# A change to a kernel

A Trainium2 kernel in raw Bass. Each change is traced through the code before it is run; then its result is given, and at the end why.

## The inputs

From the reference program:

~~~python
kernel_name = 'mk_hybrid_d1_jaxref_r8_b0eea7'
~~~

The reference program's inputs, by name, type and shape:

~~~text
L0_attn_a_x: float32 [4, 1024, 128]
L0_attn_a_Wv: float32 [128, 256]
L0_attn_a_bv: float32 [256]
L0_attn_a_Wg: float32 [128, 256]
L0_attn_a_bg: float32 [256]
L0_attn_a_Win: float32 [128, 128]
L0_attn_a_bin_: float32 [128]
L0_attn_a_Wout: float32 [256, 128]
L0_attn_a_bout: float32 [128]
L0_attn_a_g_qq: float32 [128]
L0_attn_a_b_qq: float32 [128]
L0_attn_a_g_qk: float32 [128]
L0_attn_a_b_qk: float32 [128]
L0_attn_a_g_lq: float32 [128]
L0_attn_a_b_lq: float32 [128]
L0_attn_a_g_lk: float32 [128]
L0_attn_a_b_lk: float32 [128]
L0_attn_b_q_w: float32 [16, 64, 128]
L0_attn_b_q_b: float32 [16, 1, 64]
L0_attn_b_k_w: float32 [16, 64, 128]
L0_attn_b_k_b: float32 [16, 1, 64]
L0_attn_b_v_w: float32 [16, 64, 128]
L0_attn_b_v_b: float32 [16, 1, 64]
L0_attn_b_l_w: float32 [128, 1024]
L0_attn_b_l_b: float32 [1, 128]
L0_ffn_Wr: float32 [128, 8]
L0_ffn_W1: float32 [8, 128, 512]
L0_ffn_b1: float32 [8, 512]
L0_ffn_W2: float32 [8, 512, 128]
L0_ffn_b2: float32 [8, 128]
~~~

## The kernel

This version passes the check below. Parts that the changes do not touch are left out, as marked.

~~~python
from contextlib import ExitStack
import concourse.bass as bass
from concourse import mybir
F32 = mybir.dt.float32
F32R = mybir.dt.float32r
BF16 = mybir.dt.bfloat16
U32 = mybir.dt.uint32
I32 = mybir.dt.int32
ALU = mybir.AluOpType
ACT = mybir.ActivationFunctionType
X_AXIS = mybir.AxisListType.X
P = 128
B = 4
S = 1024
T = S // P
HALF = 512
GROUP = 32
INNER = 256
EH = INNER // P
E = 8
CAP = int(S / E * 1.25)
HID = 512
HC = HID // P
SLOTS = E * CAP
ST = SLOTS // P
HEADS = 16
HD = 64
PAIRS = HEADS // 2
EPS = 1e-5
NEWTON = 3
SKIPPED = float(4 * B * SLOTS)
WQ, WQ2, WK, WV = 0, P, 2 * P, 3 * P
def bass_hybrid(nc, x, wv, bv, wg, win, wout, bout, cols_a, wr, w1, b1, w2, b2, wqkv, bqk, bvv, wl, bl, out):
    with ExitStack() as keep:
        def sb(name, shape, dt=F32, stack=keep):
            return stack.enter_context(nc.sbuf_tensor(name, shape, dt))
        def sem(name):
            return keep.enter_context(nc.semaphore(name))
        bank = keep.enter_context(nc.psum_tensor("bank", [P, 8, HALF], F32))
# ... lines 40 to 57 left out
        before = sb("before", [P, P], BF16)
# ... lines 59 to 68 left out
        xslots = nc.dram_tensor("xslots", [B * SLOTS, P], F32, kind="Internal").ap()
        yslots = nc.dram_tensor("yslots", [B * SLOTS, P], F32, kind="Internal").ap()
# ... lines 71 to 97 left out
        c_dup = [sem("c_dup0"), sem("c_dup1")]
        c_proj, c_hi, c_pev = (sem(n) for n in ("c_proj", "c_hi", "c_pev"))
        c_low, c_high, c_phalf, g_half = sem("c_low"), sem("c_high"), sem("c_phalf"), sem("g_half")
        c_qk, c_max, c_exp, c_vs, c_av = (sem(n) for n in ("c_qk", "c_max", "c_exp", "c_vs", "c_av"))
        c_ctx, c_out, c_res = sem("c_ctx"), sem("c_out"), sem("c_res")
# ... lines 103 to 109 left out
        def hold(engine, s, value):
            engine.wait_ge(s, value)
            engine.sem_inc(waits, 1)
        class Steps:
            def __init__(self, engine, s):
                self.engine, self.sem, self.n = engine, s, 0
            def wait(self):
                self.engine.wait_ge(self.sem, self.n)
            def done(self, ins):
                self.n = self.n + 1
                ins.then_inc(self.sem, 1)
            def then(self, ins):
                self.done(ins)
                self.wait()
# ... lines 124 to 131 left out
        LN_ROUTE, LN_MAIN = 0, 5
        def norms_vector(v, step, norms, m=None):
            def row_tile(b, t):
                return xres[:, bass.ds(b * T + t, 1), :].rearrange("p a c -> p (a c)")
# ... lines 136 to 161 left out
        def bias_vector(v, step, n, b, bias):
            xb = xres[:, bass.ds(b * T, T), :]
            v.wait_ge(ln_xhat, (n + 1) * T)
            step.done(nc.vector.tensor_tensor(xb, xb, bias[:].unsqueeze(1).to_broadcast([P, T, P]), ALU.add))
        def xT_scalar(a, n):
            for h in range(2):
                c = slice(h * HALF, (h + 1) * HALF)
                a.wait_ge(ln_tr, 2 * n + h + 1)
                nc.scalar.activation(xT[:, c], bank[:, LN_MAIN + h, :], ACT.Copy).then_inc(ln_xT, 1)
                a.wait_ge(ln_xT, 2 * n + h + 1)
                nc.scalar.activation(xT_hi[:, c], xT[:, c], ACT.Copy).then_inc(ln_hi, 1)
        def xT_lo_vector(v, n):
            for h in range(2):
                c = slice(h * HALF, (h + 1) * HALF)
                v.wait_ge(ln_hi, n + h + 2)
                nc.vector.tensor_tensor(xT_lo[:, c], xT[:, c], xT_hi[:, c].bitcast(F32), ALU.subtract).then_inc(ln_lo, 1)
        def ln_tensor(pe, n, xh, bk):
            for t in range(T):
                pe.wait_ge(ln_xhat, n * T + t + 1)
                ins = nc.tensor.transpose(bank[:, bk + t // 4, (t % 4) * P:(t % 4 + 1) * P], xh[:, t, :], ident[:])
                if t % 4 == 3:
                    ins.then_inc(ln_tr, 1)
        def ln_scalar(a, n, dst, bk):
            for h in range(2):
                a.wait_ge(ln_tr, 2 * n + h + 1)
                nc.scalar.activation(dst[:, h * HALF:(h + 1) * HALF], bank[:, bk + h, :], ACT.Copy).then_inc(ln_xT, 1)
        def cols(i, n=P):
            return slice(i * n, (i + 1) * n)
        stage_f = keep
        def small(name, dt=F32):
            return sb(name, [P, T, E], dt, stack=stage_f)
# ... lines 193 to 211 left out
        THIRD_A, THIRD_C = 4, 1
        TR = [(2, 0, 4), (3, 4, 8), (4, 8, ST)]
        def over_e(t):
            return t.unsqueeze(2).to_broadcast([P, T, E])
        def logits_tensor(pe, m, n):
            pe.wait_ge(ln_xT, 2 * n + 2)
            for t in range(T):
                ins = nc.tensor.matmul(bank[:, 0, t * E:(t + 1) * E], xT_r[:, cols(t)], wr_sb[:], start=True, stop=True)
            ins.then_inc(f_lg, 1)
        def positions(pe, m):
            pe.wait_ge(f_m, m + 1)
            pos = bank[:, 1, 0:T * E].rearrange("p (t e) -> p t e", e=E)
            nc.tensor.matmul(bank[:, 1, 0:T * E], before[:], chosen[:].rearrange("p t e -> p (t e)"), start=True, stop=False)
            for t in range(T - 1):
                ins = nc.tensor.matmul(pos[:, t + 1:T, :], ones[:], chosen[:, t:t + 1, :].to_broadcast([P, T - 1 - t, E]),
                                       start=False, stop=(t == T - 2))
            ins.then_inc(f_pos, 1)
        def slots_tensor(pe, m, third):
            pe.wait_ge(f_ld, 16 * (m + 1))
            for bk, lo, hi in TR[:2] + [(third, *TR[2][1:])]:
                for i in range(lo, hi):
                    ins = nc.tensor.transpose(bank[:, bk, cols(i - lo)], slots_sb[:, i, :], ident[:])
                ins.then_inc(f_str, 1)
        def experts_tensor(pe, m, beside, residual=None):
            def up(e):
                if e >= 2:
                    pe.wait_ge(f_ha, E * m + e - 1)
                for c in range(HC):
                    ins = nc.tensor.matmul(bank[:, 2 + 2 * (e % 2) + c // 2, cols(c % 2, CAP)], w1_sb[:, e, cols(c)],
                                           xsT[:, cols(e, CAP)], start=True, stop=True)
                ins.then_inc(f_h, 1)
            def down(e):
                if e == 0 and residual:
                    pe.wait_ge(*residual)
                pe.wait_ge(f_ha, E * m + e + 1)
                if e >= 2:
                    pe.wait_ge(f_ya, E * m + e - 1)
                for c in range(HC):
                    ins = nc.tensor.matmul(bank[:, 6 + e % 2, 0:CAP], w2_sb[:, e, c, :], hT[:, e % 2, c, :],
                                           start=(c == 0), stop=(c == HC - 1))
                ins.then_inc(f_y, 1)
# ... lines 253 to 268 left out
            def beside(e):
                if e == 4:
                    ln_tensor(pe, n, xhat_r, LN_ROUTE)
                if e == 5:
                    logits_tensor(pe, m, n)
                if e == E:
                    positions(pe, m)
                    pe.wait_ge(f_ya, E * m - 1)
                    ln_tensor(pe, n + 1, xhat, LN_MAIN)
# ... lines 278 to 283 left out
        def first_norm_tensor(pe):
            def beside(e):
                if e == E:
                    pe.wait_ge(f_ya, E * B - 1)
                    for h in range(2):
                        pe.wait_ge(m_xhat, h + 1)
                        for t in range(4):
                            ins = nc.tensor.transpose(bank[:, LN_MAIN + h, t * P:(t + 1) * P], xhat[:, 4 * h + t, :], ident[:])
                        ins.then_inc(m_tr, 1)
            return beside
        def first_norm_scalar(a):
            def beside(e):
                if e == E:
                    for h in range(2):
                        c = slice(h * HALF, (h + 1) * HALF)
                        a.wait_ge(m_tr, h + 1)
                        nc.scalar.activation(xT[:, c], bank[:, LN_MAIN + h, :], ACT.Copy).then_inc(m_xT, 1)
            return beside
        def probs_scalar(a, m):
            a.wait_ge(f_sub, m + 1)
            nc.scalar.activation(ex[:], lg[:], ACT.Exp).then_inc(f_exp, 1)
        def behind_scalar(a, m, n, third, with_experts=True):
            def beside(e):
                if e == 4:
                    ln_scalar(a, n, xT_r, LN_ROUTE)
                if e == 5:
                    probs_scalar(a, m)
                if e == E:
                    xT_scalar(a, n + 1)
# ... lines 313 to 318 left out
        def slots_scalar(a, m, places):
            for i, (bk, lo, hi) in enumerate(places):
                a.wait_ge(f_str, 3 * m + i + 1)
                nc.scalar.activation(xsT[:, lo * P:hi * P], bank[:, bk, 0:(hi - lo) * P], ACT.Copy).then_inc(f_xs, 1)
        def experts_scalar(a, m, beside, kept_st=None):
            def hidden(e):
                if e >= 2:
                    a.wait_ge(f_y, E * m + e - 1)
                a.wait_ge(f_h, E * m + e + 1)
                for c in range(HC):
                    ins = nc.scalar.activation(hT[:, e % 2, c, :], bank[:, 2 + 2 * (e % 2) + c // 2, cols(c % 2, CAP)],
                                               ACT.Relu, bias=b1_sb[:, e * HC + c:e * HC + c + 1])
                ins.then_inc(f_ha, 1)
            def answer(e):
                a.wait_ge(f_y, E * m + e + 1)
                nc.scalar.activation(yT[:, cols(e, CAP)], bank[:, 6 + e % 2, 0:CAP], ACT.Identity,
                                     bias=b2_sb[:, e:e + 1]).then_inc(f_ya, 1)
# ... lines 336 to 387 left out
        ROUTE_STEPS = 4 + 5 + 1 + 5 + 3 + 4 + 3
        def norm_steps(rows):
            return rows * T + 5 + 3 * NEWTON
        def combine_tiles(v, step, m, b, k, tiles):
            if k == 0 and tiles[0] == 0:
                step.then(nc.vector.tensor_copy(wtok[:].rearrange("p k t -> p (k t)"),
                                                wtok_ring[:, bass.ds(b, 1), :].rearrange("p a c -> p (a c)")))
            if tiles[0] == 0:
                hold(v, f_ga[k], 16 * T * m)
            if k == 1 and tiles[0] == 0:
                hold(v, f_comb, 2 * T * m + T)
            for t in tiles:
                xr = xres[:, bass.ds(b * T + t, 1), :].rearrange("p a c -> p (a c)")
                nc.vector.scalar_tensor_tensor(out=xr, in0=yg[:, k, t, :], scalar=wtok[:, k, t:t + 1], in1=xr,
                                               op0=ALU.mult, op1=ALU.add).then_inc(f_comb, 1)
        def combine_vector(v, step, m, b):
            for k in range(2):
                combine_tiles(v, step, m, b, k, range(T))
            hold(v, f_comb, 2 * T * (m + 1))
        def scatter(p, m):
            hold(p, f_idx, m + 1)
            for k in range(2):
                for t in range(T):
                    nc.gpsimd.indirect_dma_start(out=xslots[:, :], out_offset=bass.IndirectOffsetOnAxis(ap=row_s[:, k, t:t + 1], axis=0),
                                                 in_=xhat_r[:, t, :], in_offset=None,
                                                 bounds_check=B * SLOTS - 1, oob_is_err=False).then_inc(f_sc, 16)
        def gather(p, step, m, b):
            hold(p, f_comb, 2 * T * m)
            step.then(nc.gpsimd.tensor_copy(row_g[:].rearrange("p k t -> p (k t)"),
                                            row_ring[:, bass.ds(b, 1), :].rearrange("p a c -> p (a c)")))
            hold(p, f_st, 16 * (m + 1))
            for k in range(2):
                for t in range(T):
                    nc.gpsimd.indirect_dma_start(out=yg[:, k, t, :], out_offset=None, in_=yslots[:, :],
                                                 in_offset=bass.IndirectOffsetOnAxis(ap=row_g[:, k, t:t + 1], axis=0),
                                                 bounds_check=B * SLOTS - 1, oob_is_err=False).then_inc(f_ga[k], 16)
        def load_slots(sp, m, b):
            hold(sp, f_st, 16 * m)
            hold(sp, f_sc, 256 * m)
            sp.dma_start(slots_sb[:], xslots[bass.ds(b * SLOTS, SLOTS), :].rearrange("(i p) c -> p i c", p=P)).then_inc(f_ld, 16)
        def store_slots(sp, m, b):
            hold(sp, f_ys, 3 * (m + 1))
            sp.dma_start(yslots[bass.ds(b * SLOTS, SLOTS), :].rearrange("(i p) c -> p i c", p=P), slots_sb[:]).then_inc(f_st, 16)
# ... lines 431 to 434 left out
        WG, WVA = P, P + INNER
# ... lines 436 to 448 left out
        V_BANK = [0, 1, 6, 7]
        KV_BANK = [6, 6, 7, 7, 4, 4, 5]
        def a_tensor(pe, r, n, with_experts=True):
# ... lines 452 to 460 left out
            for e in range(EH):
                c = slice(WG + e * P, WG + (e + 1) * P)
                for h in range(2):
                    x_hi, x_lo, o = xT_hi[:, cols(h, HALF)], xT_lo[:, cols(h, HALF)], bank[:, 4 - 2 * e + h, :]
                    nc.tensor.matmul(o, wa_hi[:, c], x_hi, start=True, stop=False)
                    nc.tensor.matmul(o, wa_lo[:, c], x_hi, start=False, stop=False)
# ... lines 467 to 526 left out
        def a_scalar(a, r):
            for h in range(2):
                a.wait_ge(a_xproj, 2 * r + h + 1)
                nc.scalar.activation(base[:, cols(h, HALF)], bank[:, 7 - h, :], ACT.Silu, bias=ca[:, 2:3]).then_inc(a_xs, 1)
            for e in range(EH):
                for h in range(2):
                    a.wait_ge(a_gproj, 4 * r + 2 * e + h + 1)
                    nc.scalar.activation(gateT[:, e, cols(h, HALF)], bank[:, 4 - 2 * e + h, :], ACT.Silu,
                                         bias=ca[:, e:e + 1]).then_inc(a_gs, 1)
            for k in range(4):
# ... lines 537 to 542 left out
            for h in range(2):
                a.wait_ge(a_u, 2 * r + h + 1)
                nc.scalar.activation(relu_m[:, cols(h, HALF)], relu_m[:, cols(h, HALF)], ACT.Square).then_inc(a_usq, 1)
        def a_vector(v, step, r, n, b):
            xT_lo_vector(v, n)
# ... lines 548 to 555 left out
            for h in range(2):
                v.wait_ge(a_sq, 2 * r + h + 1)
                nc.vector.scalar_tensor_tensor(
                    out=relu_m[:, cols(h, HALF)].rearrange("p (t c) -> p t c", c=P),
                    in0=bank[:, 2 + h, :].rearrange("p (t c) -> p t c", c=P), scalar=0.0,
                    in1=m_quad[:].unsqueeze(1).to_broadcast([P, 4, P]), op0=ALU.max, op1=ALU.mult).then_inc(a_u, 1)
            for h in range(2):
                v.wait_ge(a_sl, 2 * r + h + 1)
                step.done(nc.vector.tensor_tensor(
                    attnT[:, cols(h, HALF)].rearrange("p (t c) -> p t c", c=P),
                    bank[:, h, :].rearrange("p (t c) -> p t c", c=P),
                    m_lin[:].unsqueeze(1).to_broadcast([P, 4, P]), ALU.mult))
            step.wait()
            for h in range(2):
                v.wait_ge(a_usq, 2 * r + h + 1)
                nc.vector.tensor_tensor(attnT[:, cols(h, HALF)], relu_m[:, cols(h, HALF)], attnT[:, cols(h, HALF)],
                                        ALU.add).then_inc(a_at, 1)
            for t in range(1, T):
# ... lines 574 to 580 left out
            for e in range(EH):
                for h in range(2):
                    v.wait_ge(a_o, 4 * r + 2 * e + h + 1)
                    nc.vector.tensor_tensor(gateT[:, e, cols(h, HALF)], bank[:, (2 if e == 0 else 0) + h, :],
                                            gateT[:, e, cols(h, HALF)], ALU.mult).then_inc(a_gated, 1)
            for h in range(2):
                v.wait_ge(a_out, 2 * r + h + 1)
# ... lines 588 to 591 left out
        stage_c = ExitStack()
        qst = [sb(f"q{i}", [P, S], stack=stage_c) for i in range(2)]
        kst = [sb(f"k{i}", [P, S], stack=stage_c) for i in range(2)]
        kst2 = [sb(f"ks{i}", [P, S], stack=stage_c) for i in range(2)]
        vst = [sb(f"v{i}", [P, T, P], stack=stage_c) for i in range(2)]
        prob = [[sb(f"prob{i}{h}", [P, S], stack=stage_c) for h in range(2)] for i in range(3)]
# ... lines 598 to 603 left out
        SC = [(0, 1), (2, 3)]
        CX = (4, 5)
        PJ = (6, 7)
        FIRST_PJ = (7, 6, 5, 2, 4, 5)
        STEPS = PAIRS * T
        LAST = B * STEPS - 1
        NPAIRS = B * PAIRS
        def rows(h):
            return slice(h * HD, (h + 1) * HD)
        def chunks_of(b):
            out = {13: ("xr", 0), 14: ("xr", 1), 15: ("lg", 0), 19: ("pos", 0)}
            if b < B - 1:
                out.update({28: ("ln", 0), 29: ("ln", 1)})
            if b == B - 1:
                return out
            for i in range(3):
                out[33 + i] = ("slots", i)
                out[60 + i] = ("answers", i)
            for e in range(E):
                out[36 + 3 * e], out[37 + 3 * e], out[38 + 3 * e] = ("up", 2 * e), ("up", 2 * e + 1), ("down", e)
            return out
        LONG = ("lg", "down")
        CHUNK = {}
        for b in range(B):
            for s, (kind, i) in sorted(chunks_of(b).items()):
                CHUNK[b * STEPS + s] = (len(CHUNK), kind, i)
        def chunk_at(b, s):
            return CHUNK[b * STEPS + s][0]
        def project(pe, pi, k, bk):
            b, row = pi // PAIRS, pi % PAIRS
            xT_c = xTs[b % 2]
            if pi == 0 and k == 0:
                pe.wait_ge(load_c, 48)
            if pi == 0 and k < 2:
                pe.wait_ge(m_xT, k + 1)
            elif row == 0 and k == 0:
                pe.wait_ge(g_free, chunk_at(b - 1, 29) + 1)
            if k < 4:
                c = (WK, WK, WQ, WQ2)[k]
                for h in range(2):
                    ins = nc.tensor.matmul(bank[rows(h), bk, :], wqkv_sb[:, row, c + h * HD:c + (h + 1) * HD], xT_c[:, cols(k % 2, HALF)],
                                           start=True, stop=True)
            else:
                for t in range(4):
                    for h in range(2):
                        ins = nc.tensor.matmul(bank[rows(h), bk, cols(t)], xT_c[:, cols(8 * (k - 4) + 2 * t + h, HD)],
                                               wqkv_sb[:, row, WV:WV + P], start=True, stop=True)
            ins.then_inc(c_proj, 1)
        def project_piece(pe, pi, k, r, first, t):
            b, row = pi // PAIRS, pi % PAIRS
            xT_c, bk = xTs[b % 2], PJ[0]
            if row == 0 and k == 0 and t == 0:
                pe.wait_ge(g_free, chunk_at(b - 1, 29) + 1)
            if k < 4 and t == 0:
                c = (WK, WK, WQ, WQ2)[k]
                for h in range(2):
                    ins = nc.tensor.matmul(bank[rows(h), bk, :], wqkv_sb[rows(r), row, c + h * HD:c + (h + 1) * HD],
                                           xT_c[rows(r), cols(k % 2, HALF)], start=first, stop=not first)
                ins.then_inc(c_phalf if first else c_proj, 1)
            if k >= 4:
                for h in range(2):
                    ins = nc.tensor.matmul(bank[rows(h), bk, cols(t)], xT_c[rows(r), cols(8 * (k - 4) + 2 * t + h, HD)],
                                           wqkv_sb[rows(r), row, WV:WV + P], start=first and t == 0, stop=not first and t == 3)
                if t == 3:
                    ins.then_inc(c_phalf if first else c_proj, 1)
        def out_piece(pe, pi, n, r, first, t):
            if n == 0 and t == 0:
                pe.wait_ge(c_ctx, 2 * (pi + 1))
            for h in range(2):
                ins = nc.tensor.matmul(bank[rows(h), PJ[0], cols(t)], ctxT[rows(r), cols(8 * n + 2 * t + h, HD)],
                                       wl_sb[rows(r), pi % PAIRS, :], start=first and t == 0, stop=not first and t == 3)
            if t == 3:
                ins.then_inc(c_phalf if first else c_out, 1)
        def pj_piece(pe, g, r, first, t):
            pi, j = g // T, g % T
            if j < 6 and pi < NPAIRS - 1:
                project_piece(pe, pi + 1, j, r, first, t)
            if j >= 6 and pi > 0:
                out_piece(pe, pi - 1, j - 6, r, first, t)
        def out_tensor(pe, pi, n, bk):
            if n == 0:
                pe.wait_ge(c_ctx, 2 * (pi + 1))
            for t in range(4):
                for h in range(2):
                    ins = nc.tensor.matmul(bank[rows(h), bk, cols(t)], ctxT[:, cols(8 * n + 2 * t + h, HD)], wl_sb[:, pi % PAIRS, :],
                                           start=True, stop=True)
            ins.then_inc(c_out, 1)
        def out_vector(v, pi, n, bk):
            b = pi // PAIRS
            v.wait_ge(c_out, 2 * pi + n + 1)
            if n == 0:
                v.wait_ge(c_res, 2 * pi)
            xr = xres[:, b * T + 4 * n:b * T + 4 * n + 4, :]
            nc.vector.tensor_tensor(xr, bank[:, bk, :].rearrange("p (t c) -> p t c", c=P), xr, ALU.add).then_inc(c_res, 1)
        def qk_evac(a, pi, k, bk):
            row, par = pi % PAIRS, pi % 2
            if pi == 0 and k == 2:
                a.wait_ge(c_bias, 1)
            a.wait_ge(c_proj, 6 * pi + k + 1)
            dst = (kst if k < 2 else qst)[par][:, cols(k % 2, HALF)]
            c, scale = ((2, 1.0), (2, 1.0), (0, HD ** -0.5), (1, HD ** -0.5))[k]
            nc.scalar.activation(dst, bank[:, bk, :], ACT.Identity, bias=bqk_sb[:, row, c:c + 1], scale=scale).then_inc(c_hi, 1)
        def v_evac(v, pi, k, bk):
            v.wait_ge(c_proj, 6 * pi + k + 1)
            nc.vector.tensor_tensor(vst[pi % 2][:, 4 * (k - 4):4 * (k - 3), :],
                                    bank[:, bk, :].rearrange("p (t c) -> p t c", c=P),
                                    bvv_sb[:, pi % PAIRS, :].unsqueeze(1).to_broadcast([P, 4, P]), ALU.add).then_inc(c_pev, 1)
        def scores(pe, g):
            pi, j = g // T, g % T
            if j == 0:
                pe.wait_ge(c_hi, 4 * (pi + 1))
            for h in range(2):
                if j == 0:
                    pe.wait_ge(c_dup[h], 16 * (pi + 1))
                if g > 0:
                    pe.wait_ge(c_exp, 2 * g + h - 1)
                for half in range(2):
                    r, n = rows(half), (h + half) % 2
                    kk = (kst2 if n else kst)[pi % 2]
                    for c in range(2):
                        ins = nc.tensor.matmul(bank[rows(c), SC[h][n], :], kk[r, cols(2 * j + c, HD)], qst[pi % 2][r, cols(n, HALF)],
                                               start=True, stop=True)
                ins.then_inc(c_qk, 1)
        def context_part(pe, g, r, n, first):
            j, s = g % T, g % 2
            for h in range(2):
                ins = nc.tensor.matmul(bank[rows(h), CX[n], :], vsc[s][rows(r), rows(h)], prob[g % 3][h][rows(r), cols(n, HALF)],
                                       start=(j == 0 and first), stop=(j == T - 1 and not first))
            return ins
        def context_first(pe, g):
            pi, j = g // T, g % T
            if j > 0:
                pe.wait_ge(c_av, g)
            elif pi > 0:
                pe.wait_ge(c_ctx, 2 * pi - 1)
            pe.wait_ge(c_vs, g + 1)
            context_part(pe, g, 0, 0, True).then_inc(c_low, 1)
            if j == 0 and pi > 0:
                pe.wait_ge(c_ctx, 2 * pi)
            context_part(pe, g, 1, 1, True).then_inc(c_high, 1)
        def score_max(v, g):
            s = g % 2
            for h in range(2):
                v.wait_ge(c_qk, 2 * g + h + 1)
                nc.vector.tensor_reduce(nmx[:, 2 * s + h:2 * s + h + 1], bank[:, SC[h][0]:SC[h][0] + 2, :],
                                        mybir.AxisListType.XY, ALU.max, negate=True).then_inc(c_max, 1)
        def score_exp(a, g):
            s = g % 2
            if g > 2:
                a.wait_ge(c_av, g - 2)
            for h in range(2):
                a.wait_ge(c_max, 2 * g + h + 1)
                nc.scalar.activation(prob[g % 3][h][:].rearrange("p (n c) -> p n c", c=HALF), bank[:, SC[h][0]:SC[h][0] + 2, :],
                                     ACT.Exp, bias=nmx[:, 2 * s + h:2 * s + h + 1],
                                     accum_out=zsum[:, 2 * s + h:2 * s + h + 1]).then_inc(c_exp, 1)
        def scale_v(v, step, g):
            pi, j, s = g // T, g % T, g % 2
            v.wait_ge(c_exp, 2 * g + 2)
            step.then(nc.vector.reciprocal(zinv[:, 2 * s:2 * s + 2], zsum[:, 2 * s:2 * s + 2]))
            if g > 1:
                v.wait_ge(c_av, g - 1)
            nc.vector.tensor_tensor(vsc[s][:].rearrange("p (h c) -> p h c", c=HD),
                                    vst[pi % 2][:, j, :].rearrange("p (h c) -> p h c", c=HD),
                                    zinv[:, 2 * s:2 * s + 2].unsqueeze(2).to_broadcast([P, 2, HD]), ALU.mult).then_inc(c_vs, 1)
        def ctx_evac(a, pi):
            a.wait_ge(c_av, T * (pi + 1))
            if pi > 0:
                a.wait_ge(c_out, 2 * pi)
            for n in range(2):
                nc.scalar.activation(ctxT[:, cols(n, HALF)], bank[:, CX[n], :], ACT.Copy).then_inc(c_ctx, 1)
        def pj_wait(pe, pi, j):
            if j == 0 and pi >= 2:
                pe.wait_ge(c_res, 2 * (pi - 1))
            elif j == 0 and pi == 0:
                pe.wait_ge(c_hi, 2)
            elif j == 0:
                pe.wait_ge(c_pev, 2 * (pi + 1))
            elif j < 5:
                pe.wait_ge(c_hi, 4 * (pi + 1) + j)
            elif j == 5:
                pe.wait_ge(c_pev, 2 * (pi + 1) + 1)
            elif j == 6 and pi < NPAIRS - 1:
                pe.wait_ge(c_pev, 2 * (pi + 2))
            elif j == 6:
                pe.wait_ge(c_res, 2 * (pi - 1))
            else:
                pe.wait_ge(c_res, 2 * (pi - 1) + 1)
        def chunk_wait(pe, g):
            b = g // STEPS
            n, kind, i = CHUNK[g]
            if kind == "xr":
                pe.wait_ge(g_xhat, 2 * b + i + 1)
            if kind == "ln":
                pe.wait_ge(m_xhat, 2 * (b + 1) + i + 1)
            if kind == "pos":
                pe.wait_ge(g_chosen, b + 1)
            if kind == "slots" and i == 0:
                pe.wait_ge(g_ld, 16 * (b + 1))
            if n > 0:
                pe.wait_ge(g_free, n)
        def turned(bk, lo, hi, src, r):
            for t in range(lo, hi):
                for c in range(2):
                    ins = nc.tensor.matmul(bank[rows(c), bk, cols(2 * t + r, HD)], src(t)[rows(r), rows(c)], ident[rows(r), rows(r)],
                                           start=True, stop=True)
            return ins
        def chunk_piece(pe, g, r, first, q):
            b = g // STEPS
            n, kind, i = CHUNK[g]
            bk = PJ[1]
            last = q == (3 if kind in LONG else 1)
            if kind == "xr":
                ins = turned(bk, 2 * q, 2 * q + 2, lambda t: xhat_r[:, 4 * i + t, :], r)
            elif kind == "ln":
                ins = turned(bk, 2 * q, 2 * q + 2, lambda t: xhat[:, 4 * i + t, :], r)
            elif kind == "slots":
                count = TR[i][2] - TR[i][1]
                ins = turned(bk, q * count // 2, (q + 1) * count // 2, lambda t: slots_sb[:, TR[i][1] + t, :], r)
            elif kind == "answers":
                count = TR[i][2] - TR[i][1]
                ins = turned(bk, q * count // 2, (q + 1) * count // 2, lambda t: yT[:, cols(TR[i][1] + t)], r)
            elif kind == "lg":
                for t in (2 * q, 2 * q + 1):
                    for h in range(2):
                        ins = nc.tensor.matmul(bank[rows(h), bk, t * E:(t + 1) * E], xT_r[rows(r), cols(2 * t + h, HD)], wr_sb[rows(r), :],
                                               start=first and t == 0, stop=not first and t == T - 1)
            elif kind == "pos":
                pos = bank[:, bk, 0:T * E].rearrange("p (t e) -> p t e", e=E)
                if q == 0:
                    for c in range(2):
                        nc.tensor.matmul(bank[rows(c), bk, 0:T * E], before[rows(r), rows(c)],
                                         chosen[rows(r)].rearrange("p t e -> p (t e)"), start=first, stop=False)
                for t in (range(3) if q == 0 else range(3, T - 1)):
                    for c in range(2):
                        ins = nc.tensor.matmul(pos[rows(c), t + 1:T, :], ones[rows(r), rows(c)],
                                               chosen[rows(r), t:t + 1, :].to_broadcast([HD, T - 1 - t, E]),
                                               start=False, stop=not first and t == T - 2)
            elif kind == "up":
                e = i // 2
                for h in range(2):
                    ins = nc.tensor.matmul(bank[rows(h), bk, cols(q, CAP)], w1_sb[rows(r), e, cols(4 * (i % 2) + 2 * q + h, HD)],
                                           xsT[rows(r), cols(e, CAP)], start=first and q == 0, stop=not first and q == 1)
            else:
                for h in range(2):
                    ins = nc.tensor.matmul(bank[rows(h), bk, 0:CAP], w2_sb[rows(r), i, q, rows(h)], hT[rows(r), i % 2, q, :],
                                           start=first and q == 0, stop=not first and q == HC - 1)
            if last:
                ins.then_inc(g_half if first else g_full, 1)
        def chunk_scalar(a, g):
            b = g // STEPS
            n, kind, i = CHUNK[g]
            src = bank[:, PJ[1], :]
            if kind == "lg":
# ... lines 857 to 862 left out
            if kind == "xr":
                nc.scalar.activation(xT_r[:, cols(i, HALF)], src, ACT.Copy).then_inc(g_free, 1)
            elif kind == "ln":
                nc.scalar.activation(xTs[(b + 1) % 2][:, cols(i, HALF)], src, ACT.Copy).then_inc(g_free, 1)
            elif kind == "slots":
                lo, hi = TR[i][1:]
# ... lines 869 to 881 left out
        def row_of(b, t):
            return xres[:, b * T + t, :]
        def stats_vector(v, step, c0, b, tiles):
            for t in tiles:
                step.done(nc.vector.bn_stats(stats[:, c0 + t, :], row_of(b, t)))
        def aggr_vector(v, step, c0):
            step.wait()
            for t in range(T):
                ins = nc.vector.bn_aggr(meanvar[:, c0 + t, :], stats[:, c0 + t, :])
            step.done(ins)
        def newton_vector(v, step, c0, rounds, first):
            c = slice(c0, c0 + T)
            y, z = rstd[:, c], newton[:, c]
            step.wait()
            if first:
                step.then(nc.vector.tensor_scalar(varp[:, c], meanvar[:, c, 1], EPS, None, ALU.add))
                step.done(nc.vector.tensor_scalar(half_var[:, c], varp[:, c], -0.5, None, ALU.mult))
                step.then(nc.vector.tensor_scalar(z.bitcast(I32), varp[:, c].bitcast(I32), 1, None, ALU.arith_shift_right))
                step.then(nc.vector.tensor_tensor(y.bitcast(I32), magic[:, c], z.bitcast(I32), ALU.subtract))
            for _ in range(rounds):
                step.then(nc.vector.tensor_tensor(z, y, y, ALU.mult))
                step.then(nc.vector.tensor_tensor(z, z, half_var[:, c], ALU.mult))
                step.then(nc.vector.scalar_tensor_tensor(out=y, in0=z, scalar=1.5, in1=y, op0=ALU.add, op1=ALU.mult))
        def xhat_vector(v, c0, b, xh, half, done):
            for t in range(4 * half, 4 * half + 4):
                c = c0 + t
                ins = nc.vector.tensor_scalar(xh[:, t, :], row_of(b, t), meanvar[:, c, 0:1], rstd[:, c:c + 1], ALU.subtract, ALU.mult)
            ins.then_inc(done, 1)
# ... lines 910 to 951 left out
            def best(k, p_now):
                step.then(nc.vector.tensor_reduce(ptop[:, k, :], p_now[:], X_AXIS, ALU.max))
                step.then(nc.vector.tensor_tensor(eq[:], p_now[:], over_e(ptop[:, k, :]), ALU.is_equal))
                step.then(nc.vector.tensor_tensor(key[:], eq[:], rev[:].unsqueeze(1).to_broadcast([P, T, E]), ALU.mult))
                step.then(nc.vector.tensor_reduce(rk[:], key[:], X_AXIS, ALU.max))
                step.then(nc.vector.tensor_tensor(oh[:, k], key[:], over_e(rk[:]), ALU.is_equal))
# ... lines 958 to 994 left out
                step.wait()
            else:
                v.wait_ge(comb, c_n + T)
            for t in tiles:
                c = k * T + t
                nc.vector.scalar_tensor_tensor(out=row_of(fb, t), in0=yg[:, k, t, :], scalar=wtok_ring[:, fb, c:c + 1], in1=row_of(fb, t),
                                               op0=ALU.mult, op1=ALU.add).then_inc(comb, 1)
        COMBINE = {5: (0, 0, 4), 6: (0, 4, 8), 14: (1, 0, 4), 15: (1, 4, 8)}
        def side_vector(v, step, g):
            b, s = g // STEPS, g % STEPS
            if s in COMBINE:
                k, lo, hi = COMBINE[s]
                f_combine_vector(v, step, b, k, range(lo, hi))
            if 7 <= s < 14:
                f_norm_vector(v, step, b, s - 7)
            if 16 <= s < 19:
                f_route_vector(v, step, b, s - 16)
            if 20 <= s < 22:
                f_route_vector(v, step, b, s - 17)
            if b < B - 1 and 22 <= s < 29:
                c_norm_vector(v, step, b + 1, s - 22)
            if b < B - 1 and s == 30:
                c_norm_vector(v, step, b + 1, 7)
        def c_tensor(pe):
            for k in range(6):
                if k == 3:
                    pe.wait_ge(f_ys, 3 * B)
                if k == 5:
                    pe.wait_ge(c_hi, 3)
                project(pe, 0, k, FIRST_PJ[k])
            scores(pe, 0)
            scores(pe, 1)
            pe.wait_ge(c_pev, 2)
            halves = chunks = 0
            for g in range(LAST + 1):
                pi, j = g // T, g % T
                pj = pi < NPAIRS - 1 if j < 6 else pi > 0
                if pj:
                    halves = halves + 1
                if g < LAST - 1:
                    scores(pe, g + 2)
                context_first(pe, g)
                if g not in CHUNK:
                    if pj:
                        pj_wait(pe, pi, j)
                    for t in range(2):
                        pj_piece(pe, g, 0, True, t)
                    pe.wait_ge(c_low, g + 1)
                    context_part(pe, g, 1, 0, False)
                    for t in range(2, 4):
                        pj_piece(pe, g, 0, True, t)
                    pe.wait_ge(c_high, g + 1)
                    context_part(pe, g, 0, 1, False).then_inc(c_av, 1)
                    if pj:
                        pe.wait_ge(c_phalf, halves)
                    for t in range(4):
                        pj_piece(pe, g, 1, False, t)
                    continue
                chunks = chunks + 1
                long = CHUNK[g][1] in LONG
                chunk_wait(pe, g)
                chunk_piece(pe, g, 0, True, 0)
                if pj:
                    pj_wait(pe, pi, j)
                pj_piece(pe, g, 1, True, 0)
                chunk_piece(pe, g, 0, True, 1)
                pj_piece(pe, g, 1, True, 1)
                if long:
                    for q in range(2, 4):
                        chunk_piece(pe, g, 0, True, q)
                        pj_piece(pe, g, 1, True, q)
                pe.wait_ge(c_high, g + 1)
                context_part(pe, g, 0, 1, False)
                if not long:
                    for t in range(2, 4):
                        pj_piece(pe, g, 1, True, t)
                pe.wait_ge(c_low, g + 1)
                context_part(pe, g, 1, 0, False).then_inc(c_av, 1)
                if pj:
                    pe.wait_ge(c_phalf, halves)
                pj_piece(pe, g, 0, False, 0)
                pe.wait_ge(g_half, chunks)
                chunk_piece(pe, g, 1, False, 0)
                pj_piece(pe, g, 0, False, 1)
                if long:
                    for q in range(1, 3):
                        chunk_piece(pe, g, 1, False, q)
                        pj_piece(pe, g, 0, False, q + 1)
                    chunk_piece(pe, g, 1, False, 3)
                else:
                    for t in range(2, 4):
                        pj_piece(pe, g, 0, False, t)
                    chunk_piece(pe, g, 1, False, 1)
            pe.wait_ge(c_res, 2 * (NPAIRS - 1))
            pe.wait_ge(g_free, len(CHUNK))
            slots_tensor(pe, B, 0)
            for n in range(2):
                out_tensor(pe, NPAIRS - 1, n, PJ[n])
        def c_scalar(a):
            for k in range(4):
                qk_evac(a, 0, k, FIRST_PJ[k])
            score_exp(a, 0)
            score_exp(a, 1)
            for g in range(LAST + 1):
                pi, j = g // T, g % T
                if j == 0 and pi > 0:
                    ctx_evac(a, pi - 1)
                if 1 <= j < 5 and pi < NPAIRS - 1:
                    qk_evac(a, pi + 1, j - 1, PJ[0])
                if g - 1 in CHUNK and CHUNK[g - 1][1] != "lg":
                    chunk_scalar(a, g - 1)
                if g - 2 in CHUNK and CHUNK[g - 2][1] == "lg":
                    chunk_scalar(a, g - 2)
                if g < LAST - 1:
                    score_exp(a, g + 2)
            ctx_evac(a, NPAIRS - 1)
        def c_vector(v, step):
            v.wait_ge(load_c, 48)
            bq = bqk_sb[:, :, 0:2]
            nc.vector.tensor_scalar(bq, bq, HD ** -0.5, None, ALU.mult).then_inc(c_bias, 1)
            for k in range(4, 6):
                v_evac(v, 0, k, FIRST_PJ[k])
            score_max(v, 0)
            c_norm_vector(v, step, 0, 7)
            score_max(v, 1)
            scale_v(v, step, 0)
            for g in range(LAST + 1):
                pi, j = g // T, g % T
                if g < LAST - 1:
                    score_max(v, g + 2)
                if g < LAST:
                    scale_v(v, step, g + 1)
                side_vector(v, step, g)
                if j in (4, 5) and pi < NPAIRS - 1:
                    v_evac(v, pi + 1, j, PJ[0])
                if j >= 6 and pi > 0:
                    out_vector(v, pi - 1, j - 6, PJ[0])
            for n in range(2):
                out_vector(v, NPAIRS - 1, n, PJ[n])
            hold(v, c_res, 2 * NPAIRS)
        def k_swap(sp, pi):
            hold(sp, c_hi, 4 * pi + 2)
            for h in range(2):
                sp.dma_start(kst2[pi % 2][rows(1 - h), :], kst[pi % 2][rows(h), :]).then_inc(c_dup[h], 16)
        def store_out(sp, b):
            sp.dma_start(out[b * S:(b + 1) * S, :].rearrange("(t p) c -> p t c", p=P),
                         xres[:, b * T:(b + 1) * T, :]).then_inc(stored, 16)
        def c_sync(sp):
            k_swap(sp, 0)
            for g in range(LAST + 1):
                b, s, pi, j = g // STEPS, g % STEPS, g // T, g % T
                if j == 2 and pi < NPAIRS - 1:
                    k_swap(sp, pi + 1)
                fb = (b - 1) % B
# ... lines 1149 to 1162 left out
        def paced(p, g):
            hold(p, c_qk, 2 * min(g + 3, LAST + 1))
        def c_gather(p, b, ks):
            fb = (b - 2) % B
# ... lines 1167 to 1170 left out
            else:
# ... lines 1172 to 1175 left out
                else:
                    hold(p, f_st, 16 * (B + 1))
                ga, g0 = g_ga, b * STEPS + 1
            for k in ks:
                for t in range(T):
# ... lines 1181 to 1186 left out
        def c_scatter(p, b):
            hold(p, g_idx, b + 1)
            for k in range(2):
                for t in range(T):
                    if t % 2 == 0:
                        paced(p, b * STEPS + 22 + (k * T + t) // 2)
                    nc.gpsimd.indirect_dma_start(out=xslots[:, :], out_offset=bass.IndirectOffsetOnAxis(ap=row_s[:, k, t:t + 1], axis=0),
                                                 in_=xhat_r[:, t, :], in_offset=None,
                                                 bounds_check=B * SLOTS - 1, oob_is_err=False).then_inc(g_sc, 16)
        def c_gpsimd(p):
            c_gather(p, 0, range(2))
            for b in range(B - 1):
                c_scatter(p, b)
                c_gather(p, b + 1, range(2))
            c_scatter(p, B - 1)
# ... lines 1202 to 1206 left out
        SPREAD = [(0, 0, 4), (1, 4, 8), (5, 8, ST)]
        def split_last(p):
            for h in range(2):
                hold(p, ln_xhat, T * 2 * B + 4 * h + 4)
                t = slice(4 * h, 4 * h + 4)
                nc.gpsimd.tensor_copy(xh_hi[:, t, :], xhat_r[:, t, :]).then_inc(t_hi, 1)
                p.wait_ge(t_hi, h + 1)
                nc.gpsimd.tensor_tensor(xh_lo[:, t, :], xhat_r[:, t, :], xh_hi[:, t, :].bitcast(F32), ALU.subtract).then_inc(t_lo, 1)
# ... lines 1215 to 1233 left out
        def spread_tensor(pe, m):
            pe.wait_ge(t_lo, 2)
            for t in range(T):
                pe.wait_ge(t_oh, t + 1)
                for bk, lo, hi in SPREAD:
                    for part in (xh_hi, xh_lo):
                        ins = nc.tensor.matmul(bank[:, bk, 0:(hi - lo) * P], part[:, t, :],
                                               oh_t[t][:].rearrange("p e c -> p (e c)")[:, lo * P:hi * P],
                                               start=(t == 0 and part is xh_hi), stop=(t == T - 1 and part is xh_lo))
                    if t == T - 1:
                        ins.then_inc(f_str, 1)
        def last_norm_tensor(pe):
            def beside(e):
                if e == 2:
                    ln_tensor(pe, 2 * B, xhat_r, LN_ROUTE)
                if e == 3:
                    logits_tensor(pe, B, 2 * B)
                if e == 6:
                    positions(pe, B)
            return beside
        def last_norm_scalar(a):
            def beside(e):
                if e == 2:
                    ln_scalar(a, 2 * B, xT_r, LN_ROUTE)
                if e == 3:
                    probs_scalar(a, B)
            return beside
        def gather_last(p):
            hold(p, f_idx, B + 1)
            hold(p, g_comb, 2 * T * B)
            hold(p, f_st, 16 * (B + 2))
            for h in range(2):
                for t in range(4 * h, 4 * h + 4):
                    for k in range(2):
                        c = k * T + t
                        nc.gpsimd.indirect_dma_start(out=yg[:, k, t, :], out_offset=None, in_=yslots[:, :],
                                                     in_offset=bass.IndirectOffsetOnAxis(ap=row_ring[:, B - 1, c:c + 1], axis=0),
                                                     bounds_check=B * SLOTS - 1, oob_is_err=False).then_inc(f_ga[h], 16)
        def combine_last(v):
            for h in range(2):
                v.wait_ge(f_ga[h], 16 * T * B)
                for k in range(2):
                    if k == 1:
                        v.wait_ge(f_comb, 2 * T * B + T * h + 4)
                    for t in range(4 * h, 4 * h + 4):
                        c = k * T + t
                        nc.vector.scalar_tensor_tensor(out=row_of(B - 1, t), in0=yg[:, k, t, :], scalar=wtok_ring[:, B - 1, c:c + 1],
                                                       in1=row_of(B - 1, t), op0=ALU.mult, op1=ALU.add).then_inc(f_comb, 1)
# ... lines 1282 to 1427 left out
ZEROED = 2 * 16 * (B * ST // T)
def kernel(**inputs):
# ... lines 1430 to 1432 left out
    def get(name):
        return np.asarray(inputs["L0_" + name])
    def attn(name):
        return get("attn_a_" + name)
    cols_a = np.stack([*attn("bg").reshape(EH, P), attn("bin_")] +
                      [attn(n) for n in ("g_qq", "b_qq", "g_qk", "b_qk", "g_lq", "b_lq", "g_lk", "b_lk")], axis=1)
    def pairs(c, swap):
        w, b = get(f"attn_b_{c}_w").reshape(PAIRS, 2, HD, P), get(f"attn_b_{c}_b").reshape(PAIRS, 2, HD)
        w, b = (w[:, ::-1], b[:, ::-1]) if swap else (w, b)
        return w.reshape(PAIRS, P, P).transpose(2, 0, 1), b.reshape(PAIRS, P).T
# ... lines 1443 to 1454 left out
    args = {n: nc.dram_tensor("in_" + n, a.shape, mybir.dt.from_np(a.dtype), kind="ExternalInput").ap() for n, a in arrays.items()}
    result = nc.dram_tensor("out_x", (B * S, P), F32, kind="ExternalOutput").ap()
# ... lines 1457 to 1460 left out
~~~

## The check

Each version is built for the chip and then run in the instruction-level simulator with its race detector on. The run must end, and the outputs must be finite and agree with the reference within bounds. A version can fail by a data race, a semaphore race, a deadlock, NaN or inf, wrong values, a read of memory that it has not written, or a refusal by the build. The simulator fills memory that was never written with NaN and refuses most reads of bytes that still belong to an earlier tile.

## Change 1, to the kernel above

~~~diff
--- before.py
+++ after.py
@@ -664,16 +664,29 @@
                 for h in range(2):
                     ins = nc.tensor.matmul(bank[rows(h), bk, cols(t)], xT_c[rows(r), cols(8 * (k - 4) + 2 * t + h, HD)],
                                            wqkv_sb[rows(r), row, WV:WV + P], start=first and t == 0, stop=not first and t == 3)
-                if t == 3:
-                    ins.then_inc(c_phalf if first else c_proj, 1)
+                if first and t % 2:
+                    ins.then_inc(c_phalf, 1)
+                if not first and t == 3:
+                    ins.then_inc(c_proj, 1)
         def out_piece(pe, pi, n, r, first, t):
             if n == 0 and t == 0:
                 pe.wait_ge(c_ctx, 2 * (pi + 1))
             for h in range(2):
                 ins = nc.tensor.matmul(bank[rows(h), PJ[0], cols(t)], ctxT[rows(r), cols(8 * n + 2 * t + h, HD)],
                                        wl_sb[rows(r), pi % PAIRS, :], start=first and t == 0, stop=not first and t == 3)
-            if t == 3:
-                ins.then_inc(c_phalf if first else c_out, 1)
+            if first and t % 2:
+                ins.then_inc(c_phalf, 1)
+            if not first and t == 3:
+                ins.then_inc(c_out, 1)
+        HALVES = [0]
+        for g in range(B * STEPS):
+            pi, j = g // T, g % T
+            there = pi < NPAIRS - 1 if j < 6 else pi > 0
+            HALVES.append(HALVES[-1] + (there and (1 if j < 4 else 2)))
+        def pj_second(pe, g, r, t):
+            if HALVES[g + 1] > HALVES[g] and (t == 0 or (t == 2 and g % T >= 4)):
+                pe.wait_ge(c_phalf, HALVES[g] + 1 + t // 2)
+            pj_piece(pe, g, r, False, t)
         def pj_piece(pe, g, r, first, t):
             pi, j = g // T, g % T
             if j < 6 and pi < NPAIRS - 1:
@@ -1025,12 +1038,10 @@
             scores(pe, 0)
             scores(pe, 1)
             pe.wait_ge(c_pev, 2)
-            halves = chunks = 0
+            chunks = 0
             for g in range(LAST + 1):
                 pi, j = g // T, g % T
                 pj = pi < NPAIRS - 1 if j < 6 else pi > 0
-                if pj:
-                    halves = halves + 1
                 if g < LAST - 1:
                     scores(pe, g + 2)
                 context_first(pe, g)
@@ -1045,10 +1056,8 @@
                         pj_piece(pe, g, 0, True, t)
                     pe.wait_ge(c_high, g + 1)
                     context_part(pe, g, 0, 1, False).then_inc(c_av, 1)
-                    if pj:
-                        pe.wait_ge(c_phalf, halves)
                     for t in range(4):
-                        pj_piece(pe, g, 1, False, t)
+                        pj_second(pe, g, 1, t)
                     continue
                 chunks = chunks + 1
                 long = CHUNK[g][1] in LONG
@@ -1070,20 +1079,18 @@
                         pj_piece(pe, g, 1, True, t)
                 pe.wait_ge(c_low, g + 1)
                 context_part(pe, g, 1, 0, False).then_inc(c_av, 1)
-                if pj:
-                    pe.wait_ge(c_phalf, halves)
-                pj_piece(pe, g, 0, False, 0)
+                pj_second(pe, g, 0, 0)
                 pe.wait_ge(g_half, chunks)
                 chunk_piece(pe, g, 1, False, 0)
-                pj_piece(pe, g, 0, False, 1)
+                pj_second(pe, g, 0, 1)
                 if long:
                     for q in range(1, 3):
                         chunk_piece(pe, g, 1, False, q)
-                        pj_piece(pe, g, 0, False, q + 1)
+                        pj_second(pe, g, 0, q + 1)
                     chunk_piece(pe, g, 1, False, 3)
                 else:
                     for t in range(2, 4):
-                        pj_piece(pe, g, 0, False, t)
+                        pj_second(pe, g, 0, t)
                     chunk_piece(pe, g, 1, False, 1)
             pe.wait_ge(c_res, 2 * (NPAIRS - 1))
             pe.wait_ge(g_free, len(CHUNK))
~~~

### Trace

1. The hunks, in the diff's order.
 - `project_piece`, k >= 4: the first pass now increments `c_phalf` at t = 1 and t = 3. The second pass still increments `c_proj` at t = 3. The bank is `PJ[0]` = 6.
 - `out_piece`: the same split for `c_phalf` and `c_out`, also in bank 6.
 - New `HALVES` list and `pj_second`, which waits on `c_phalf` at t = 0 and, for j >= 4, at t = 2.
 - `c_tensor`: the counter `halves` goes.
 - Non-chunk steps: `pe.wait_ge(c_phalf, halves)` goes and four `pj_second(pe, g, 1, t)` calls replace the second pass.
 - Chunk steps: the same removal, with `pj_second(pe, g, 0, ...)` at t = 0, 1, 2, 3.

2. Do the new counts match the increments? For pi = 0, j = 0..3 each give one increment (`k < 4 and t == 0`), j = 4 and 5 give two each, and j = 6 and 7 give none because `pi > 0` is false. So HALVES runs 0, 1, 2, 3, 4, 6, 8, 8, 8. For pi = 1 the steps give 1, 1, 1, 1, 2, 2, 2, 2, so HALVES[16] = 20. For pi = 31, j < 6 gives none and j = 6, 7 give two each. The total is 8 + 30*12 + 4 = 372. `there and (...)` yields False where nothing is issued, which adds as 0. The counts agree.

3. Can a wait hang? At g = 4, t = 0 waits for 5 and t = 2 waits for 6. The first pass has issued both increments before either wait, on the same queue. At g = 6, HALVES[7] equals HALVES[6], so no wait is made, and `pj_piece` issues nothing. At g = 255 (pi = 31, j = 7) the values are 371 and 372. No cycle comes from this semaphore.

4. Can a wait be met by a different increment? `c_phalf` is incremented only on TensorE matmuls, and the Trainium skill's TensorE page says that matmuls start and complete in program order. Count 5 can only be the t = 1 matmul of g = 4. The semaphore itself has one ordered source.

5. Are the new names safe? `HALVES` is built after `STEPS`, `NPAIRS` and `T`. The loop assigns `g`, `pi`, `j` in the outer function, but the printed step loops and helpers bind their own. Whether an omitted line relies on an outer `g` or `j` cannot be seen. `pj_second` calls `pj_piece` before its definition in text, but only runs later, so the name is bound.

6. Steps with j < 4, for example g = 0. The first pass has one pair of matmuls at t = 0 over all of bank 6, with the increment on the second. `pj_second` at t = 0 waits for HALVES[0] + 1 = 1, the same value as the old `halves`. At t = 1..3 nothing is issued, since `project_piece` needs `t == 0`. This path is unchanged.

7. Steps with j >= 4, non-chunk, g = 4 (k = 4, r = 0 first). Issue order on TensorE:
 - t = 0, 1 from row half 0 to bank 6 columns 0..255, with count 5 at t = 1;
 - `wait c_low`, then `context_part(1, 0)` to bank 4;
 - t = 2, 3 from row half 0 to bank 6 columns 256..511, with count 6 at t = 3;
 - `wait c_high`, then `context_part(0, 1)` to bank 5, which increments `c_av`;
 - wait for count 5, then second-pass t = 0 and t = 1 from row half 1 to bank 6 columns 0..255;
 - wait for count 6, then t = 2 and t = 3.

8. Do the accumulated bytes stay ordered? Second-pass t = 0 and 1 add to columns whose first writes finished at count 5. Columns 256..511 are protected by count 6. The second pass has start false, and only first-pass t = 0 clears the bits of the bank, before all of these. The sums themselves have a closing wait.

9. Is bank 6 free of other writers when second-pass t = 0 starts? The first-pass t = 2 and 3 matmuls use rows 0..63, and the second-pass matmuls use rows 64..127: different row tiles. Both write bank 6, partitions 0..63 and 64..127 through `rows(h)`. Count 5 says nothing about t = 2 or t = 3. The old wait, with one increment on t = 3, did cover them.

10. Could another wait cover it? `c_low` and `c_high` for this step are incremented in `context_first`, before any projection piece, so they do not cover t = 3. The `context_part(0, 1)` increment on `c_av` is not waited on by TensorE until `context_first` of g + 1. `scores` waits came earlier in the step. Nothing orders completion of first-pass t = 3 before second-pass t = 0.

11. Does queue order suffice here? The PSUM page of the Trainium skill states that different row tiles may not access one bank at the same time and that software must synchronise them; two such writes of one tiling mode into one bank and quadrant raise a collision even though both are TensorE's. The TensorE page's tiling part also has matmuls in distinct row groups starting about 4 ns apart. In-order completion does not keep them apart in time. Disjoint columns do not help, because the conflict is by bank and quadrant.

12. Chunk steps: g = 13 has pi = 1, j = 5. The first pass uses r = 1 for t = 0..3, then `wait c_low` and `context_part(1, 0)`. `pj_second(pe, g, 0, 0)` waits only for the t = 1 increment, so row half 0 can write bank 6 beside t = 3 of row half 1. `wait g_half` follows only after this piece, and its increment was issued before first-pass t = 3. A long step such as g = 15 (j = 7) has the same gap.

13. Do the printed lines otherwise keep one row tile per bank? `scores` sends rows 0 and rows 1 to different banks through `n = (h + half) % 2`, the context parts pair banks 4 and 5 with `c_low` and `c_high`, and `turned` writes disjoint columns per r but still sits behind `g_half`. These closing waits are the protection that bank 6 now lacks for j >= 4.

14. Evacuation: `c_proj` and `c_out` still rise on second-pass t = 3, after both first-pass waits. `v_evac` and `out_vector` are therefore unaffected.

15. Weighing: counts, hangs and accumulated values close. What stays open is the overlap of first-pass t = 2, 3 with second-pass t = 0, 1 in bank 6, first met at g = 4. The forecast is a PSUM bank conflict reported as a race. The remaining doubt is whether the detector compares same-engine row tiles by bank or only by bytes.

Verdict before the run: it fails with a data race (chance of passing: 27 in 100).

### Result

The version failed with a data race.

~~~text
PsumBankConflict: PSUM bank conflict (core 0): PE WRITE(bank) and the earlier PE WRITE(bank) both use PSUM bank 6, partitions 0-31, and nothing orders them: the earlier instruction is PE instruction #981 and engine PE is only synchronized with PE instructions through #976. PSUM collision: two Tensor Engine matmuls from different row tiles (stationary operands at SBUF partitions 0 and 64, tiling mode 64x64) write the same PSUM bank quadrant (partitions 0-63 and 0-63) without ordering. The PE array runs different row tiles of one tiling mode concurrently; on trn2 this is NRT error 1004 (PSUM_COLLISION) at 4 or more fp32 columns per matmul and silently wrong sums at 1-2 columns.
Prior Instruction I-9321 :  PE Matmult out=[dt.float32@bank_set+3456:[[4096, 64], [1, 128]]] in=[dt.float32@wqkv_sb_set+896:[[4096, 64], [1, 128]], dt.float32@xT_set+384:[[1024, 64], [1, 64]]] start_tensor_calc=False stop_tensor_calc=False tile_size=(64, 64) tile_position=(0, 0) 
Current Instruction I-9327 :  PE Matmult wait:S[c_phalf]>=5 out=[dt.float32@bank_set+3072:[[4096, 64], [1, 128]]] in=[dt.float32@wqkv_sb_set+263040:[[4096, 64], [1, 128]], dt.float32@xT_set+65536:[[1024, 64], [1, 64]]] start_tensor_calc=False stop_tensor_calc=False tile_size=(64, 64) tile_position=(64, 0) 
~~~

## Why change 1 failed

Another version passed the same check. Against the failing version (the hunks that bear on the fault; one other is left out):

~~~diff
--- before.py
+++ after.py
@@ -664,29 +664,16 @@
                 for h in range(2):
                     ins = nc.tensor.matmul(bank[rows(h), bk, cols(t)], xT_c[rows(r), cols(8 * (k - 4) + 2 * t + h, HD)],
                                            wqkv_sb[rows(r), row, WV:WV + P], start=first and t == 0, stop=not first and t == 3)
-                if first and t % 2:
-                    ins.then_inc(c_phalf, 1)
-                if not first and t == 3:
-                    ins.then_inc(c_proj, 1)
+                if t == 3:
+                    ins.then_inc(c_phalf if first else c_proj, 1)
         def out_piece(pe, pi, n, r, first, t):
             if n == 0 and t == 0:
                 pe.wait_ge(c_ctx, 2 * (pi + 1))
             for h in range(2):
                 ins = nc.tensor.matmul(bank[rows(h), PJ[0], cols(t)], ctxT[rows(r), cols(8 * n + 2 * t + h, HD)],
                                        wl_sb[rows(r), pi % PAIRS, :], start=first and t == 0, stop=not first and t == 3)
-            if first and t % 2:
-                ins.then_inc(c_phalf, 1)
-            if not first and t == 3:
-                ins.then_inc(c_out, 1)
-        HALVES = [0]
-        for g in range(B * STEPS):
-            pi, j = g // T, g % T
-            there = pi < NPAIRS - 1 if j < 6 else pi > 0
-            HALVES.append(HALVES[-1] + (there and (1 if j < 4 else 2)))
-        def pj_second(pe, g, r, t):
-            if HALVES[g + 1] > HALVES[g] and (t == 0 or (t == 2 and g % T >= 4)):
-                pe.wait_ge(c_phalf, HALVES[g] + 1 + t // 2)
-            pj_piece(pe, g, r, False, t)
+            if t == 3:
+                ins.then_inc(c_phalf if first else c_out, 1)
         def pj_piece(pe, g, r, first, t):
             pi, j = g // T, g % T
             if j < 6 and pi < NPAIRS - 1:
@@ -1038,60 +1029,62 @@
             scores(pe, 0)
             scores(pe, 1)
             pe.wait_ge(c_pev, 2)
-            chunks = 0
+            halves = chunks = 0
+            begun = False
             for g in range(LAST + 1):
                 pi, j = g // T, g % T
                 pj = pi < NPAIRS - 1 if j < 6 else pi > 0
+                if pj:
+                    halves = halves + 1
                 if g < LAST - 1:
-                    scores(pe, g + 2)
+                    scores(pe, g + 2, begun)
+                begun = pj and j >= 4 and g < LAST - 2
                 context_first(pe, g)
+                if pj and g not in CHUNK:
+                    pj_wait(pe, pi, j)
                 if g not in CHUNK:
-                    if pj:
-                        pj_wait(pe, pi, j)
-                    for t in range(2):
+                    for t in range(4):
                         pj_piece(pe, g, 0, True, t)
                     pe.wait_ge(c_low, g + 1)
                     context_part(pe, g, 1, 0, False)
-                    for t in range(2, 4):
-                        pj_piece(pe, g, 0, True, t)
                     pe.wait_ge(c_high, g + 1)
                     context_part(pe, g, 0, 1, False).then_inc(c_av, 1)
-                    for t in range(4):
-                        pj_second(pe, g, 1, t)
+                    if pj:
+                        pe.wait_ge(c_phalf, halves)
+                    for t in range(3):
+                        pj_piece(pe, g, 1, False, t)
+                    if begun:
+                        score_part(pe, g + 3, 0, 0)
+                    pj_piece(pe, g, 1, False, 3)
                     continue
                 chunks = chunks + 1
                 long = CHUNK[g][1] in LONG
+                pieces = 4 if long else 2
                 chunk_wait(pe, g)
-                chunk_piece(pe, g, 0, True, 0)
                 if pj:
                     pj_wait(pe, pi, j)
-                pj_piece(pe, g, 1, True, 0)
-                chunk_piece(pe, g, 0, True, 1)
-                pj_piece(pe, g, 1, True, 1)
-                if long:
-                    for q in range(2, 4):
-                        chunk_piece(pe, g, 0, True, q)
-                        pj_piece(pe, g, 1, True, q)
+                for t in range(4):
+                    pj_piece(pe, g, 0, True, t)
+                    if t < pieces:
+                        chunk_piece(pe, g, 1, True, t)
                 pe.wait_ge(c_high, g + 1)
                 context_part(pe, g, 0, 1, False)
-                if not long:
-                    for t in range(2, 4):
-                        pj_piece(pe, g, 1, True, t)
                 pe.wait_ge(c_low, g + 1)
                 context_part(pe, g, 1, 0, False).then_inc(c_av, 1)
-                pj_second(pe, g, 0, 0)
                 pe.wait_ge(g_half, chunks)
-                chunk_piece(pe, g, 1, False, 0)
-                pj_second(pe, g, 0, 1)
+                chunk_piece(pe, g, 0, False, 0)
+                if pj:
+                    pe.wait_ge(c_phalf, halves)
+                pj_piece(pe, g, 1, False, 0)
+                for t in range(1, 3):
+                    if t < pieces:
+                        chunk_piece(pe, g, 0, False, t)
+                    pj_piece(pe, g, 1, False, t)
                 if long:
-                    for q in range(1, 3):
-                        chunk_piece(pe, g, 1, False, q)
-                        pj_second(pe, g, 0, q + 1)
-                    chunk_piece(pe, g, 1, False, 3)
-                else:
-                    for t in range(2, 4):
-                        pj_second(pe, g, 0, t)
-                    chunk_piece(pe, g, 1, False, 1)
+                    chunk_piece(pe, g, 0, False, 3)
+                if begun:
+                    score_part(pe, g + 3, 0, 0)
+                pj_piece(pe, g, 1, False, 3)
             pe.wait_ge(c_res, 2 * (NPAIRS - 1))
             pe.wait_ge(g_free, len(CHUNK))
             slots_tensor(pe, B, 0)
~~~

The message's rule, which the Trainium skill's PSUM page shares, is that two matmuls from different row tiles of one tiling mode may not write one PSUM bank and quadrant unordered.

The pair is in step g = 4. I-9321 writes at offset 3456, which is 384 columns past 3072. That is first-pass `t` = 3, `h` = 0, with operands at partition 0. I-9327 writes at 3072, which is second-pass `t` = 0, with operands at partition 64. It carries only `c_phalf>=5`.

Steps 0 to 3 give counts 1 to 4. `if first and t % 2:` makes count 5 the `t` = 1 matmul, and `HALVES[g] + 1 + t // 2` asks for exactly that at `t` = 0. The message orders PE only through #976, likely that matmul, while I-9321 is #981. Disjoint columns do not help.

For `j` >= 4 the repair raises `c_phalf` only at `if t == 3:`, and it puts `pe.wait_ge(c_phalf, halves)` before the whole second pass. That covers every first-pass write, so it cures the fault.

On a chip this hazard is real: the message gives error 1004 at 4 or more columns, and these matmuls have 128. Whether the context matmuls issued between the two would keep them apart in time was not run.

The trace in hindsight. Steps 9 to 11 decided it: count 5 leaves first-pass t = 2 and t = 3 uncovered, no other wait covers them, and in-order completion does not separate row tiles. The recount agrees: HALVES 0, 1, 2, 3, 4, 6, 8, 8, 8, then 20 at index 16, total 372, and 371 and 372 waited for at g = 255. The result settles the doubt of step 15: the checker compares row tiles by bank quadrant, since columns 384 and 0 do not overlap. It also bears out g = 4 as the first place. The chunk-step gap of step 12 is the same fault and was not reached; the passing version waits for `halves` there too. Step 5 left open whether omitted lines use an outer `g` or `j`.

To carry over. When a TensorE completion wait between two row tiles of one tiling mode is split by columns, check that every earlier write of the other row tile to that bank quadrant is still covered, because disjoint columns do not protect the bank.
